# A change to a kernel

A Trainium2 kernel in Tile. Each change is traced through the code before it is run; then its result is given, and at the end why.

## The reference

~~~python
import numpy as np
import jax
import jax.numpy as jnp
def _softmax(x, axis=-1):
    return jax.nn.softmax(x, axis=axis)
def _gelu(x):
    return jax.nn.gelu(x, approximate=True)
def _silu(x):
    return jax.nn.silu(x)
def _sigmoid(x):
    return jax.nn.sigmoid(x)
def _layernorm(x, axis=-1, eps=1e-5):
    m = jnp.mean(x, axis=axis, keepdims=True)
    v = jnp.var(x, axis=axis, keepdims=True)
    return (x - m) / jnp.sqrt(v + eps)
def _scatter_add(tgt, idx, src, axis=0):
    return tgt.at[idx].add(src)
def _segment_sum(src, seg, n):
    return jax.ops.segment_sum(src, seg, n)
kernel_name = 'mk_rec_standalone_d1_rec_c7bc2d'
def setup_inputs(seed: int = 0):
    np.random.seed(seed)
    _w = jnp.asarray
    def _rec_inputs():
        import jax
        import jax.numpy as jnp
        _rk = jax.random.key(seed)
        r_xi = -0.00246261 + 1.0015 * jax.random.normal(jax.random.fold_in(_rk, 1), (1024, 39, 16), jnp.float32)
        r_xj = -0.00224831 + 0.998178 * jax.random.normal(jax.random.fold_in(_rk, 2), (1024, 39, 16), jnp.float32)
        return r_xi, r_xj
    r_xi, r_xj = _rec_inputs()
    def _L0_rec_setup():
        import jax, jax.numpy as jnp
        import numpy as np
        B, F0, F1, E, C = (256, 39, 39, 16, 1)
        _ROWS, _COLS = np.tril_indices(F1, k=-1)
        I = _ROWS.shape[0]
        BN_EPS = 1e-05
        key = jax.random.key(seed)
        k1, k2, k3 = jax.random.split(key, 3)
        xi = jax.random.normal(k1, (B, F0, E), dtype=jnp.float32)
        xj = jax.random.normal(k2, (B, F1, E), dtype=jnp.float32)
        bound = float(np.sqrt(6.0 / (E + E)))
        W = jax.random.uniform(k3, (C, E, E), dtype=jnp.float32, minval=-bound, maxval=bound)
        gamma = jnp.ones((I,), dtype=jnp.float32)
        beta = jnp.zeros((I,), dtype=jnp.float32)
        return {'xi': xi, 'xj': xj, 'W': W, 'gamma': gamma, 'beta': beta}
    _L0_rec_all = _L0_rec_setup()
    _L0_rec_in = {k: v for k, v in _L0_rec_all.items() if k in ('W', 'gamma', 'beta', )}
    del _L0_rec_all
    return {
        "r_xi": r_xi,
        "r_xj": r_xj,
        "L0_rec_W": _L0_rec_in["W"],
        "L0_rec_gamma": _L0_rec_in["gamma"],
        "L0_rec_beta": _L0_rec_in["beta"],
    }
def reference(r_xi, r_xj, L0_rec_W, L0_rec_gamma, L0_rec_beta):
    import jax
    import jax.numpy as jnp
    def _L0_rec_ref(xi, xj, W, gamma, beta):
        import jax, jax.numpy as jnp
        import numpy as np
        B, F0, F1, E, C = (256, 39, 39, 16, 1)
        _ROWS, _COLS = np.tril_indices(F1, k=-1)
        I = _ROWS.shape[0]
        BN_EPS = 1e-05
        rows = jnp.asarray(_ROWS)
        cols = jnp.asarray(_COLS)
        cross = xj[:, rows, :, None] * xi[:, cols, None, :]
        mean = jnp.mean(cross, axis=(0, 2, 3), keepdims=True)
        var = jnp.mean(jnp.square(cross - mean), axis=(0, 2, 3), keepdims=True)
        normed = (cross - mean) * jax.lax.rsqrt(var + BN_EPS)
        normed = normed * gamma[None, :, None, None] + beta[None, :, None, None]
        out = normed[:, :, None, :, :] * W[None, None, :, :, :]
        return jnp.transpose(out, (0, 2, 1, 3, 4))
    y = _L0_rec_ref(r_xi, r_xj, L0_rec_W, L0_rec_gamma, L0_rec_beta)
    return y
~~~

## The kernel

This version passes the check below.

~~~python
from contextlib import ExitStack
import concourse.bass as bass
import concourse.tile as tile
from concourse import mybir
from concourse._compat import with_exitstack
F32 = mybir.dt.float32
AF = mybir.ActivationFunctionType
ALU = mybir.AluOpType
AX = mybir.AxisListType
BN_EPS = 1e-5
VECTOR_ROW = 6
T = 2
PIECE = 14
POOL_I = 4
POOL_SHARE = 0.13
DEV_ON_VECTOR = ((2, 1), (4, 1), (6, 1))
ROW_GROUPS = ((19, 25), (13, 19), (25, 31), (7, 13), (31, 37), (1, 7), (37, 39))
@with_exitstack
def tile_pair_outer_batchnorm(
    ctx: ExitStack,
    tc: tile.TileContext,
    xi: bass.AP,
    xj: bass.AP,
    w: bass.AP,
    gamma: bass.AP,
    beta: bass.AP,
    out: bass.AP,
):
    nc = tc.nc
    P = nc.NUM_PARTITIONS
    NB, F, E = xi.shape
    NT = NB // P
    EE = E * E
    NP = F * (F - 1) // 2
    first = [r * (r - 1) // 2 for r in range(F)]
    cpool = ctx.enter_context(tc.tile_pool(name="cpool", bufs=1))
    xi_sb = cpool.tile([P, NT, F, E], F32, name="xi_sb")
    xj_sb = cpool.tile([P, NT, F, E], F32, name="xj_sb")
    w_sb = cpool.tile([P, 1, EE], F32, name="w_sb")
    st_sb = cpool.tile([P, 2, NP], F32, name="st_sb")
    s_sb = st_sb[:, 0:1].unsqueeze(3)
    t_sb = st_sb[:, 1]
    xi_v = xi.rearrange("(p t) f e -> p t f e", t=NT)
    xj_v = xj.rearrange("(p t) f e -> p t f e", t=NT)
    out_v = out.rearrange("(p t) o n i j -> p t (o n i j)", t=NT)
    TS = 2
    for t0 in range(0, NT, TS):
        nc.sync.dma_start(xj_sb[:, t0 : t0 + TS], xj_v[:, t0 : t0 + TS])
        nc.scalar.dma_start(xi_sb[:, t0 : t0 + TS], xi_v[:, t0 : t0 + TS])
    with tc.tile_pool(name="stat", bufs=1) as st, tc.tile_pool(
        name="dev", bufs=3
    ) as devp, tc.tile_pool(name="ps", bufs=1, space=bass.MemoryType.PSUM) as psp, tc.tile_pool(
        name="psx", bufs=3, space=bass.MemoryType.PSUM
    ) as psx:
        nc.gpsimd.dma_start(w_sb[:, 0, :], w.rearrange("o i j -> (o i j)").partition_broadcast(P))
        g_sq = st.tile([F, F], F32, name="g_sq")
        b_sq = st.tile([F, F], F32, name="b_sq")
        nc.vector.memset(g_sq, 0.0)
        nc.vector.memset(b_sq, 0.0)
        for r in range(1, F):
            n0 = first[r]
            nc.sync.dma_start(g_sq[r : r + 1, 0:r], gamma[n0 : n0 + r].unsqueeze(0))
            nc.scalar.dma_start(b_sq[r : r + 1, 0:r], beta[n0 : n0 + r].unsqueeze(0))
        ones = st.tile([P, P], F32, name="ones")
        nc.gpsimd.memset(ones, 1.0)
        eye = st.tile([F, F], F32, name="eye")
        nc.gpsimd.affine_select(
            out=eye, in_=ones[0:F, 0:F], compare_op=ALU.is_equal, fill=0.0, base=0,
            pattern=[[-1, F]], channel_multiplier=1,
        )
        total = st.tile([P, NT, 2, F], F32, name="total")
        fa = st.tile([P, NT, 2, F], F32, name="fa")
        fb = st.tile([P, NT, 2 * F + 1], F32, name="fb")
        nc.gpsimd.memset(fb[:, :, 2 * F : 2 * F + 1], 1.0)
        shift = st.tile([P, 2, F], F32, name="shift")
        shift_r = st.tile([F, 1], F32, name="shift_r")
        ps_s = psp.tile([P, 512], F32, name="ps_s")
        ps_r = psp.tile([P, 512], F32, name="ps_r")
        ps_g = [psp.tile([P, 512], F32, name=f"ps_g{k}") for k in range(3)]
        k_s = 1.0 / (TS * P * E)
        def sums(t0):
            for x, src in enumerate((xj_sb, xi_sb)):
                nc.vector.tensor_reduce(
                    total[:, t0 : t0 + TS, x], src[:, t0 : t0 + TS], AX.X, ALU.add
                )
        def shifts():
            for t in range(TS):
                nc.tensor.matmul(
                    ps_s[:, 0 : 2 * F],
                    ones,
                    total[:, t].rearrange("p x f -> p (x f)"),
                    start=t == 0,
                    stop=t == TS - 1,
                )
            for t in range(TS):
                nc.tensor.matmul(
                    ps_r[0:F, 0:1], total[:, t, 0], ones[:, 0:1], start=t == 0, stop=t == TS - 1
                )
            nc.scalar.activation(
                shift.rearrange("p x f -> p (x f)"), ps_s[:, 0 : 2 * F], AF.Copy, scale=k_s
            )
            nc.scalar.activation(shift_r, ps_r[0:F, 0:1], AF.Copy, scale=k_s)
        def squares(t0):
            for x, src in enumerate((xj_sb, xi_sb)):
                dev = devp.tile([P, TS, F, E], F32, tag="dev", name="dev")
                engine = nc.vector if (t0, x) in DEV_ON_VECTOR else nc.gpsimd
                engine.tensor_tensor(
                    dev,
                    src[:, t0 : t0 + TS],
                    shift[:, x : x + 1, :].unsqueeze(3).to_broadcast([P, TS, F, E]),
                    ALU.subtract,
                )
                nc.scalar.activation(dev, dev, AF.Square, scale=0.25)
                to = fa[:, t0 : t0 + TS, 1] if x == 0 else fb[:, t0 : t0 + TS, F : 2 * F]
                nc.vector.tensor_reduce(to, dev, AX.X, ALU.add)
                to = fa[:, t0 : t0 + TS, 0] if x == 0 else fb[:, t0 : t0 + TS, 0:F]
                nc.vector.scalar_tensor_tensor(
                    to,
                    total[:, t0 : t0 + TS, x],
                    1.0 / E,
                    shift[:, x : x + 1, :].to_broadcast([P, TS, F]),
                    ALU.mult,
                    ALU.subtract,
                )
        def gram(t0):
            for t in range(t0, t0 + TS):
                for acc, lhs in zip(ps_g, (fa[:, t, 0], fa[:, t, 1], ones[:, 0:F])):
                    nc.tensor.matmul(
                        acc[0:F, 0 : 2 * F + 1], lhs, fb[:, t], start=t == 0, stop=t == NT - 1
                    )
        sums(0)
        shifts()
        for t0 in range(0, NT, TS):
            squares(t0)
            if t0 + TS < NT:
                sums(t0 + TS)
            gram(t0)
        g1 = st.tile([F, 2 * F + 1], F32, name="g1")
        g2 = st.tile([F, 2 * F + 1], F32, name="g2")
        g3 = st.tile([F, 2 * F + 1], F32, name="g3")
        for to, acc in zip((g1, g2, g3), ps_g):
            nc.scalar.activation(to, acc[0:F, 0 : 2 * F + 1], AF.Copy, scale=1.0 / NB)
        e_ab, e_abb, e_a = g1[:, 0:F], g1[:, F : 2 * F], g1[:, 2 * F : 2 * F + 1]
        e_aab, e_aabb, e_aa = g2[:, 0:F], g2[:, F : 2 * F], g2[:, 2 * F : 2 * F + 1]
        e_b, e_bb = g3[:, 0:F], g3[:, F : 2 * F]
        u, v = shift_r, shift[0:F, 1, :]
        stt = nc.vector.scalar_tensor_tensor
        def small(name):
            return st.tile([F, F], F32, name=name)
        k, q1, q2, var, rstd, inv = (small(n) for n in ("k", "q1", "q2", "var", "rstd", "inv"))
        stq = st.tile([F, 2, F], F32, name="stq")
        mean = small("mean")
        stt(k, e_b, u, e_ab, ALU.mult, ALU.add)
        stt(k, v, e_a, k, ALU.mult, ALU.add)
        stt(mean, v, u, k, ALU.mult, ALU.add)
        stt(q1, e_bb, u, e_abb, ALU.mult, ALU.add)
        nc.vector.tensor_add(q1, q1, e_abb)
        stt(q1, q1, u, e_aabb, ALU.mult, ALU.add)
        stt(q2, e_ab, u, e_aab, ALU.mult, ALU.add)
        nc.vector.tensor_scalar_mul(q2, q2, 2.0)
        stt(q2, v, e_aa, q2, ALU.mult, ALU.add)
        nc.vector.tensor_mul(q2, q2, v)
        nc.vector.tensor_add(q1, q1, q2)
        nc.vector.tensor_mul(k, k, k)
        nc.vector.tensor_sub(q1, q1, k)
        nc.vector.tensor_scalar(var, q1, 0.0, BN_EPS, ALU.max, ALU.add)
        nc.vector.reciprocal(inv, var)
        nc.scalar.activation(rstd, inv, AF.Sqrt)
        nc.vector.tensor_mul(inv, var, rstd)
        nc.vector.tensor_mul(inv, inv, rstd)
        nc.vector.tensor_scalar(inv, inv, -0.5, 1.5, ALU.mult, ALU.add)
        nc.vector.tensor_mul(rstd, rstd, inv)
        nc.vector.tensor_mul(stq[:, 0], rstd, g_sq)
        nc.vector.tensor_mul(mean, mean, stq[:, 0])
        nc.vector.tensor_sub(stq[:, 1], b_sq, mean)
        for r0, r1 in ROW_GROUPS:
            n = r1 - r0
            wide = devp.tile([F, n, 2 * F], F32, tag="wide", name="wide")
            nc.vector.tensor_tensor(
                wide,
                stq.rearrange("p x f -> p (x f)").unsqueeze(1).to_broadcast([F, n, 2 * F]),
                eye[:, r0:r1].unsqueeze(2).to_broadcast([F, n, 2 * F]),
                ALU.mult,
            )
            ps = psx.tile([P, n, 2, F], F32, tag="ps", name="ps")
            nc.tensor.matmul(
                ps.rearrange("p r x f -> p (r x f)"),
                ones[0:F, :],
                wide.rearrange("p r f -> p (r f)"),
                start=True,
                stop=True,
            )
            for r in range(r0, r1):
                nc.scalar.copy(st_sb[:, :, first[r] : first[r] + r], ps[:, r - r0, :, 0:r])
    wpsp = ctx.enter_context(tc.tile_pool(name="wps", bufs=1, space=bass.MemoryType.PSUM))
    w_dve = wpsp.tile([P, 1, EE], F32, name="w_dve")
    nc.scalar.copy(w_dve, w_sb)
    half = T * (F - 1)
    tiles = []
    slot = 0
    mid = (F - 1) // 2
    for t0 in range(0, NT, T):
        tiles.append((mid, t0, slot * half + (t0 // T % 2) * half // 2))
        slot ^= t0 // T % 2
    for r in range(mid + 1, F):
        for t0 in range(0, NT, T):
            tiles.append((r, t0, slot * half))
            if r < F - 1:
                tiles.append((F - 1 - r, t0, slot * half + T * r))
            slot ^= 1
    rows = ctx.enter_context(tc.tile_pool(name="rows", bufs=1))
    scaled = ctx.enter_context(tc.tile_pool(name="scaled", bufs=2))
    y_sb = rows.tile([P, 2 * half, EE], F32, name="y_sb")
    xs_of = {}
    def scale_xi(k):
        r, t0, _ = tiles[k]
        n0 = first[r]
        xs = scaled.tile([P, T, r, E], F32, tag="xs", name=f"xs_{r}_{t0}")
        nc.gpsimd.tensor_tensor(
            xs,
            xi_sb[:, t0 : t0 + T, 0:r, :],
            s_sb[:, :, n0 : n0 + r, :].to_broadcast([P, T, r, E]),
            ALU.mult,
        )
        xs_of[k] = xs
    def products(k):
        r, t0, u = tiles[k]
        xs = xs_of.pop(k)
        y = y_sb[:, u : u + T * r, :].rearrange("p (t n) (i j) -> p t n i j", t=T, i=E)
        for t in range(T):
            if r <= VECTOR_ROW:
                nc.vector.tensor_tensor(
                    y[:, t],
                    xs[:, t].unsqueeze(2).to_broadcast([P, r, E, E]),
                    xj_sb[:, t0 + t, r : r + 1, :].unsqueeze(3).to_broadcast([P, r, E, E]),
                    ALU.mult,
                )
                continue
            for i in range(E):
                scale = xj_sb[:, t0 + t, r, i : i + 1]
                if i < E - POOL_I:
                    nc.scalar.activation(y[:, t, :, i, :], xs[:, t], AF.Copy, scale=scale)
                else:
                    nc.gpsimd.tensor_scalar(
                        y[:, t, :, i, :], xs[:, t], scale, 1.0, ALU.mult, ALU.mult
                    )
    def finish(k):
        r, t0, u = tiles[k]
        n0 = first[r]
        y = y_sb[:, u : u + T * r, :].rearrange("p (t n) e -> p t n e", t=T)
        split = r - (int(r * POOL_SHARE + 0.5) if r > VECTOR_ROW else 0)
        for c in range(split, r):
            nc.gpsimd.tensor_scalar(
                y[:, :, c, :], y[:, :, c, :], t_sb[:, n0 + c : n0 + c + 1], 1.0, ALU.add, ALU.mult
            )
        if split < r:
            nc.gpsimd.tensor_tensor(
                y[:, :, split:r, :],
                y[:, :, split:r, :],
                w_sb.unsqueeze(1).to_broadcast([P, T, r - split, EE]),
                ALU.mult,
            )
        pieces = -(-r // PIECE)
        for q in range(pieces):
            c0, c1 = q * r // pieces, (q + 1) * r // pieces
            for c in range(c0, min(c1, split)):
                nc.vector.scalar_tensor_tensor(
                    y[:, :, c, :],
                    y[:, :, c, :],
                    t_sb[:, n0 + c : n0 + c + 1],
                    w_dve.to_broadcast([P, T, EE]),
                    ALU.add,
                    ALU.mult,
                )
            nc.sync.dma_start(
                out_v[:, t0 : t0 + T, (n0 + c0) * EE : (n0 + c1) * EE],
                y[:, :, c0:c1, :].rearrange("p t n e -> p t (n e)"),
            )
    with tc.manual_schedule():
        scale_xi(0)
        products(0)
        scale_xi(1)
        for k in range(len(tiles)):
            if k + 1 < len(tiles) and tiles[k + 1][0] > VECTOR_ROW:
                products(k + 1)
            if k + 2 < len(tiles):
                scale_xi(k + 2)
            finish(k)
            if k + 1 in xs_of:
                products(k + 1)
_INS = ["r_xi", "r_xj", "L0_rec_W", "L0_rec_gamma", "L0_rec_beta"]
_OUTS = [((1024, 1, 741, 16, 16), "float32")]
def kernel(**inputs):
    import numpy as _np
    import concourse.bacc as _bacc
    import concourse.tile as _tile
    from concourse import mybir as _mybir
    from concourse.bass_utils import run_bass_kernel_spmd as _run
    nc = _bacc.Bacc("TRN2", target_bir_lowering=False, num_devices=1)
    arrays, args = {}, []
    for name in _INS:
        a = _np.ascontiguousarray(inputs[name])
        arrays[f"in_{name}_dram"] = a
        args.append(nc.dram_tensor(f"in_{name}_dram", a.shape, _mybir.dt.from_np(a.dtype), kind="ExternalInput").ap())
    for i, (shape, dtype) in enumerate(_OUTS):
        dt = _mybir.dt.from_np(_np.dtype(dtype))
        args.append(nc.dram_tensor(f"out_{i}_dram", shape, dt, kind="ExternalOutput").ap())
    with _tile.TileContext(nc) as tc:
        tile_pair_outer_batchnorm(tc, *args)
    r = _run(nc, [arrays], core_ids=[0])
    got = tuple(r.results[0][f"out_{i}_dram"] for i in range(len(_OUTS)))
    return got[0]
~~~

## The check

Each version is built for the chip and then run in the instruction-level simulator with its race detector on. The run must end, and the outputs must be finite and agree with the reference within bounds. A version can fail by a data race, a semaphore race, a deadlock, NaN or inf, wrong values, a read of memory that it has not written, or a refusal by the build. The simulator fills memory that was never written with NaN and refuses most reads of bytes that still belong to an earlier tile. Tile gives a tile its slot at its first write; tiles of one tag take their slots in the order in which the code first writes them, while other ready work may be reordered; a deadlock over slots is found when the kernel is built.

## Change 1, to the kernel above

~~~diff
--- before.py
+++ after.py
@@ -8,13 +8,12 @@
 ALU = mybir.AluOpType
 AX = mybir.AxisListType
 BN_EPS = 1e-5
-VECTOR_ROW = 6
 T = 2
 PIECE = 14
+FIRST_PIECES = (0, 3, 9, 19)
 POOL_I = 4
 POOL_SHARE = 0.13
-DEV_ON_VECTOR = ((2, 1), (4, 1), (6, 1))
-ROW_GROUPS = ((19, 25), (13, 19), (25, 31), (7, 13), (31, 37), (1, 7), (37, 39))
+ROW_GROUPS = ((19, 20), (20, 23), (15, 19), (23, 28), (10, 15), (28, 33), (5, 10), (33, 36), (1, 5), (36, 39))
 @with_exitstack
 def tile_pair_outer_batchnorm(
     ctx: ExitStack,
@@ -33,135 +32,270 @@
     EE = E * E
     NP = F * (F - 1) // 2
     first = [r * (r - 1) // 2 for r in range(F)]
+    half = T * (F - 1)
+    mid = (F - 1) // 2
+    tiles = [(mid, t0, t0 // T * half // 2) for t0 in range(0, NT, T)]
+    slot = 0
+    for r in range(mid + 1, F):
+        for t0 in range(0, NT, T):
+            tiles.append((r, t0, slot * half))
+            if r < F - 1:
+                tiles.append((F - 1 - r, t0, slot * half + T * r))
+            slot ^= 1
+    RAW = 2
     cpool = ctx.enter_context(tc.tile_pool(name="cpool", bufs=1))
+    scaled = ctx.enter_context(tc.tile_pool(name="scaled", bufs=2))
+    psp = ctx.enter_context(tc.tile_pool(name="ps", bufs=1, space=bass.MemoryType.PSUM))
+    psx = ctx.enter_context(tc.tile_pool(name="psx", bufs=2, space=bass.MemoryType.PSUM))
     xi_sb = cpool.tile([P, NT, F, E], F32, name="xi_sb")
     xj_sb = cpool.tile([P, NT, F, E], F32, name="xj_sb")
     w_sb = cpool.tile([P, 1, EE], F32, name="w_sb")
     st_sb = cpool.tile([P, 2, NP], F32, name="st_sb")
     s_sb = st_sb[:, 0:1].unsqueeze(3)
     t_sb = st_sb[:, 1]
+    y_sb = cpool.tile([P, 2 * half, EE], F32, name="y_sb")
+    w_dve = psp.tile([P, 1, EE], F32, name="w_dve")
     xi_v = xi.rearrange("(p t) f e -> p t f e", t=NT)
     xj_v = xj.rearrange("(p t) f e -> p t f e", t=NT)
     out_v = out.rearrange("(p t) o n i j -> p t (o n i j)", t=NT)
-    TS = 2
-    for t0 in range(0, NT, TS):
-        nc.sync.dma_start(xj_sb[:, t0 : t0 + TS], xj_v[:, t0 : t0 + TS])
-        nc.scalar.dma_start(xi_sb[:, t0 : t0 + TS], xi_v[:, t0 : t0 + TS])
-    with tc.tile_pool(name="stat", bufs=1) as st, tc.tile_pool(
-        name="dev", bufs=3
-    ) as devp, tc.tile_pool(name="ps", bufs=1, space=bass.MemoryType.PSUM) as psp, tc.tile_pool(
-        name="psx", bufs=3, space=bass.MemoryType.PSUM
-    ) as psx:
+    flat = y_sb.rearrange("p n e -> p (n e)")
+    place = {"dev": half * EE, "rest": (half + half // 2) * EE}
+    stop = {"dev": (half + half // 2) * EE, "rest": 2 * half * EE}
+    def scratch(part, parts, *shape):
+        size = 1
+        for n in shape:
+            size *= n
+        at = place[part]
+        place[part] = at + size
+        assert place[part] <= stop[part]
+        ap = flat[0:parts, at : at + size]
+        if len(shape) == 2:
+            ap = ap.rearrange("p (a b) -> p a b", b=shape[1])
+        elif len(shape) == 3:
+            ap = ap.rearrange("p (a b c) -> p a b c", b=shape[1], c=shape[2])
+        return ap
+    devs = [scratch("dev", P, T, F, E) for _ in range(7)]
+    ones = scratch("rest", P, P)
+    pick = scratch("rest", F, F, P)
+    g_sq = scratch("rest", F, F)
+    b_sq = scratch("rest", F, F)
+    total = scratch("rest", P, NT, 2 * F)
+    fa = scratch("rest", P, NT, 2 * F)
+    fb = scratch("rest", P, NT, 2 * F + 1)
+    shift = scratch("rest", P, 2, F)
+    shift_r = scratch("rest", F, 1)
+    g1, g2, g3 = (scratch("rest", F, 2 * F + 1) for _ in range(3))
+    k, mean, q1, q2, var, rstd, inv = (scratch("rest", F, F) for _ in range(7))
+    stq = scratch("rest", F, 2, F)
+    ps_s = psp.tile([P, 512], F32, name="ps_s")
+    ps_r = psp.tile([P, 512], F32, name="ps_r")
+    ps_g = [psp.tile([P, 512], F32, name=f"ps_g{n}") for n in range(3)]
+    stt = nc.vector.scalar_tensor_tensor
+    def view(n):
+        r, _, u = tiles[n]
+        return y_sb[:, u : u + T * r, :].rearrange("p (t n) e -> p t n e", t=T)
+    def product(n, engine, t, i, src):
+        r, t0, _ = tiles[n]
+        y = view(n).rearrange("p t n (i j) -> p t n i j", j=E)[:, t, :, i, :]
+        scale = xj_sb[:, t0 + t, r, i : i + 1]
+        if engine is nc.scalar:
+            nc.scalar.activation(y, src, AF.Copy, scale=scale)
+        else:
+            engine.tensor_scalar(y, src, scale, 1.0, ALU.mult, ALU.mult)
+    def raw_products(n, engine):
+        r, t0, _ = tiles[n]
+        for t in range(T):
+            for i in range(E):
+                yield lambda t=t, i=i: product(n, engine, t, i, xi_sb[:, t0 + t, 0:r, :])
+    def emit(work, count):
+        for _, step in zip(range(count), work):
+            step()
+    xs_of = {}
+    def scale_xi(n):
+        r, t0, _ = tiles[n]
+        n0 = first[r]
+        xs = scaled.tile([P, T, r, E], F32, tag="xs", name=f"xs_{r}_{t0}")
+        nc.gpsimd.tensor_tensor(
+            xs,
+            xi_sb[:, t0 : t0 + T, 0:r, :],
+            s_sb[:, :, n0 : n0 + r, :].to_broadcast([P, T, r, E]),
+            ALU.mult,
+        )
+        xs_of[n] = xs
+    def products(n):
+        xs = xs_of.pop(n)
+        for t in range(T):
+            for i in range(E):
+                product(n, nc.scalar if i < E - POOL_I else nc.gpsimd, t, i, xs[:, t])
+    def store(n, c0, c1):
+        r, t0, _ = tiles[n]
+        n0 = first[r]
+        nc.sync.dma_start(
+            out_v[:, t0 : t0 + T, (n0 + c0) * EE : (n0 + c1) * EE],
+            view(n)[:, :, c0:c1, :].rearrange("p t n e -> p t (n e)"),
+        )
+    def affine(n):
+        r = tiles[n][0]
+        y = view(n)
+        for c in range(r):
+            s_c = st_sb[:, 0, first[r] + c : first[r] + c + 1]
+            t_c = t_sb[:, first[r] + c : first[r] + c + 1]
+            if c % 2 == 0:
+                nc.scalar.activation(y[:, :, c, :], y[:, :, c, :], AF.Identity, bias=t_c, scale=s_c)
+            else:
+                nc.gpsimd.tensor_scalar(
+                    y[:, :, c, :], y[:, :, c, :], s_c, t_c, ALU.mult, ALU.add
+                )
+    def weigh(n, bounds):
+        y = view(n)
+        for c0, c1 in zip(bounds, bounds[1:]):
+            nc.vector.tensor_tensor(
+                y[:, :, c0:c1, :],
+                y[:, :, c0:c1, :],
+                w_dve.unsqueeze(1).to_broadcast([P, T, c1 - c0, EE]),
+                ALU.mult,
+            )
+            store(n, c0, c1)
+    def bounds(r):
+        pieces = -(-r // PIECE)
+        return tuple(q * r // pieces for q in range(pieces + 1))
+    def finish(n):
+        r = tiles[n][0]
+        n0 = first[r]
+        y = view(n)
+        split = r - int(r * POOL_SHARE + 0.5)
+        for c in range(split, r):
+            nc.gpsimd.tensor_scalar(
+                y[:, :, c, :], y[:, :, c, :], t_sb[:, n0 + c : n0 + c + 1], 1.0, ALU.add, ALU.mult
+            )
+        if split < r:
+            nc.gpsimd.tensor_tensor(
+                y[:, :, split:r, :],
+                y[:, :, split:r, :],
+                w_sb.unsqueeze(1).to_broadcast([P, T, r - split, EE]),
+                ALU.mult,
+            )
+        for c0, c1 in zip(bounds(r), bounds(r)[1:]):
+            for c in range(c0, min(c1, split)):
+                stt(
+                    y[:, :, c, :],
+                    y[:, :, c, :],
+                    t_sb[:, n0 + c : n0 + c + 1],
+                    w_dve.to_broadcast([P, T, EE]),
+                    ALU.add,
+                    ALU.mult,
+                )
+            store(n, c0, c1)
+    with tc.manual_schedule():
+        for t0 in range(0, NT, T):
+            nc.sync.dma_start(xj_sb[:, t0 : t0 + T], xj_v[:, t0 : t0 + T])
+            nc.scalar.dma_start(xi_sb[:, t0 : t0 + T], xi_v[:, t0 : t0 + T])
         nc.gpsimd.dma_start(w_sb[:, 0, :], w.rearrange("o i j -> (o i j)").partition_broadcast(P))
-        g_sq = st.tile([F, F], F32, name="g_sq")
-        b_sq = st.tile([F, F], F32, name="b_sq")
         nc.vector.memset(g_sq, 0.0)
         nc.vector.memset(b_sq, 0.0)
         for r in range(1, F):
-            n0 = first[r]
-            nc.sync.dma_start(g_sq[r : r + 1, 0:r], gamma[n0 : n0 + r].unsqueeze(0))
-            nc.scalar.dma_start(b_sq[r : r + 1, 0:r], beta[n0 : n0 + r].unsqueeze(0))
-        ones = st.tile([P, P], F32, name="ones")
+            nc.sync.dma_start(g_sq[r : r + 1, 0:r], gamma[first[r] : first[r] + r].unsqueeze(0))
+        for r in range(1, F):
+            queue = nc.scalar if r < 13 else nc.sync
+            queue.dma_start(b_sq[r : r + 1, 0:r], beta[first[r] : first[r] + r].unsqueeze(0))
         nc.gpsimd.memset(ones, 1.0)
-        eye = st.tile([F, F], F32, name="eye")
+        nc.gpsimd.memset(fb[:, :, 2 * F : 2 * F + 1], 1.0)
         nc.gpsimd.affine_select(
-            out=eye, in_=ones[0:F, 0:F], compare_op=ALU.is_equal, fill=0.0, base=0,
-            pattern=[[-1, F]], channel_multiplier=1,
+            out=pick, in_=ones[0:F, :].unsqueeze(1).to_broadcast([F, F, P]),
+            compare_op=ALU.is_equal, fill=0.0, base=0,
+            pattern=[[-1, F], [0, P]], channel_multiplier=1,
         )
-        total = st.tile([P, NT, 2, F], F32, name="total")
-        fa = st.tile([P, NT, 2, F], F32, name="fa")
-        fb = st.tile([P, NT, 2 * F + 1], F32, name="fb")
-        nc.gpsimd.memset(fb[:, :, 2 * F : 2 * F + 1], 1.0)
-        shift = st.tile([P, 2, F], F32, name="shift")
-        shift_r = st.tile([F, 1], F32, name="shift_r")
-        ps_s = psp.tile([P, 512], F32, name="ps_s")
-        ps_r = psp.tile([P, 512], F32, name="ps_r")
-        ps_g = [psp.tile([P, 512], F32, name=f"ps_g{k}") for k in range(3)]
-        k_s = 1.0 / (TS * P * E)
+        nc.scalar.copy(w_dve, w_sb)
+        k_s = 1.0 / (T * P * E)
+        batches = range(0, NT, T)
+        sources = (xj_sb, xi_sb)
+        def part(x):
+            return slice(x * F, (x + 1) * F)
         def sums(t0):
-            for x, src in enumerate((xj_sb, xi_sb)):
+            for x in range(2):
                 nc.vector.tensor_reduce(
-                    total[:, t0 : t0 + TS, x], src[:, t0 : t0 + TS], AX.X, ALU.add
+                    total[:, t0 : t0 + T, part(x)], sources[x][:, t0 : t0 + T], AX.X, ALU.add
                 )
-        def shifts():
-            for t in range(TS):
-                nc.tensor.matmul(
-                    ps_s[:, 0 : 2 * F],
-                    ones,
-                    total[:, t].rearrange("p x f -> p (x f)"),
-                    start=t == 0,
-                    stop=t == TS - 1,
-                )
-            for t in range(TS):
-                nc.tensor.matmul(
-                    ps_r[0:F, 0:1], total[:, t, 0], ones[:, 0:1], start=t == 0, stop=t == TS - 1
-                )
-            nc.scalar.activation(
-                shift.rearrange("p x f -> p (x f)"), ps_s[:, 0 : 2 * F], AF.Copy, scale=k_s
-            )
-            nc.scalar.activation(shift_r, ps_r[0:F, 0:1], AF.Copy, scale=k_s)
-        def squares(t0):
-            for x, src in enumerate((xj_sb, xi_sb)):
-                dev = devp.tile([P, TS, F, E], F32, tag="dev", name="dev")
-                engine = nc.vector if (t0, x) in DEV_ON_VECTOR else nc.gpsimd
-                engine.tensor_tensor(
-                    dev,
-                    src[:, t0 : t0 + TS],
-                    shift[:, x : x + 1, :].unsqueeze(3).to_broadcast([P, TS, F, E]),
-                    ALU.subtract,
-                )
-                nc.scalar.activation(dev, dev, AF.Square, scale=0.25)
-                to = fa[:, t0 : t0 + TS, 1] if x == 0 else fb[:, t0 : t0 + TS, F : 2 * F]
-                nc.vector.tensor_reduce(to, dev, AX.X, ALU.add)
-                to = fa[:, t0 : t0 + TS, 0] if x == 0 else fb[:, t0 : t0 + TS, 0:F]
-                nc.vector.scalar_tensor_tensor(
-                    to,
-                    total[:, t0 : t0 + TS, x],
-                    1.0 / E,
-                    shift[:, x : x + 1, :].to_broadcast([P, TS, F]),
-                    ALU.mult,
-                    ALU.subtract,
-                )
+        def deviation(n):
+            t0, x = n // 2 * T, n % 2
+            nc.gpsimd.tensor_tensor(
+                devs[n % 7],
+                sources[x][:, t0 : t0 + T],
+                shift[:, x : x + 1, :].unsqueeze(3).to_broadcast([P, T, F, E]),
+                ALU.subtract,
+            )
+        def square(n):
+            nc.scalar.activation(devs[n % 7], devs[n % 7], AF.Square, scale=0.25)
+        def moments(n):
+            t0, x = n // 2 * T, n % 2
+            to = fb if x else fa
+            at = slice(F, 2 * F)
+            nc.vector.tensor_reduce(to[:, t0 : t0 + T, at], devs[n % 7], AX.X, ALU.add)
+        def means(n):
+            t0, x = n // 2 * T, n % 2
+            to = fb if x else fa
+            stt(
+                to[:, t0 : t0 + T, 0:F],
+                total[:, t0 : t0 + T, part(x)],
+                1.0 / E,
+                ps_u[:, x : x + 1, :].to_broadcast([P, T, F]),
+                ALU.mult,
+                ALU.subtract,
+            )
         def gram(t0):
-            for t in range(t0, t0 + TS):
-                for acc, lhs in zip(ps_g, (fa[:, t, 0], fa[:, t, 1], ones[:, 0:F])):
+            for t in range(t0, t0 + T):
+                for acc, lhs in zip(ps_g, (fa[:, t, 0:F], fa[:, t, F : 2 * F], ones[:, 0:F])):
                     nc.tensor.matmul(
                         acc[0:F, 0 : 2 * F + 1], lhs, fb[:, t], start=t == 0, stop=t == NT - 1
                     )
+        raw0, raw1 = raw_products(0, nc.scalar), raw_products(1, nc.gpsimd)
         sums(0)
-        shifts()
-        for t0 in range(0, NT, TS):
-            squares(t0)
-            if t0 + TS < NT:
-                sums(t0 + TS)
-            gram(t0)
-        g1 = st.tile([F, 2 * F + 1], F32, name="g1")
-        g2 = st.tile([F, 2 * F + 1], F32, name="g2")
-        g3 = st.tile([F, 2 * F + 1], F32, name="g3")
+        emit(raw0, 6)
+        for t in range(T):
+            nc.tensor.matmul(
+                ps_s[:, 0 : 2 * F], ones, total[:, t], start=t == 0, stop=t == T - 1
+            )
+        for t in range(T):
+            nc.tensor.matmul(
+                ps_r[0:F, 0:1], total[:, t, 0:F], ones[:, 0:1], start=t == 0, stop=t == T - 1
+            )
+        nc.scalar.activation(
+            shift.rearrange("p x f -> p (x f)"), ps_s[:, 0 : 2 * F], AF.Copy, scale=k_s
+        )
+        nc.scalar.activation(shift_r, ps_r[0:F, 0:1], AF.Copy, scale=k_s)
+        ps_u = ps_s[:, 2 * F : 4 * F].rearrange("p (x f) -> p x f", x=2)
+        nc.scalar.copy(ps_u, shift)
+        sums(2)
+        for n in range(2 * NT // T):
+            deviation(n)
+        for n in range(2 * NT // T):
+            square(n)
+            emit(raw0, 3 if n < 6 else 2)
+            if n % 2 == 1 and n < 5:
+                sums(n + 3)
+            moments(n)
+            means(n)
+            if n % 2 == 1:
+                gram(n // 2 * T)
+        emit(raw1, 2 * E * T)
         for to, acc in zip((g1, g2, g3), ps_g):
             nc.scalar.activation(to, acc[0:F, 0 : 2 * F + 1], AF.Copy, scale=1.0 / NB)
         e_ab, e_abb, e_a = g1[:, 0:F], g1[:, F : 2 * F], g1[:, 2 * F : 2 * F + 1]
         e_aab, e_aabb, e_aa = g2[:, 0:F], g2[:, F : 2 * F], g2[:, 2 * F : 2 * F + 1]
         e_b, e_bb = g3[:, 0:F], g3[:, F : 2 * F]
         u, v = shift_r, shift[0:F, 1, :]
-        stt = nc.vector.scalar_tensor_tensor
-        def small(name):
-            return st.tile([F, F], F32, name=name)
-        k, q1, q2, var, rstd, inv = (small(n) for n in ("k", "q1", "q2", "var", "rstd", "inv"))
-        stq = st.tile([F, 2, F], F32, name="stq")
-        mean = small("mean")
+        stt(q2, e_ab, u, e_aab, ALU.mult, ALU.add)
         stt(k, e_b, u, e_ab, ALU.mult, ALU.add)
+        nc.vector.tensor_scalar_mul(q2, q2, 2.0)
         stt(k, v, e_a, k, ALU.mult, ALU.add)
+        stt(q2, v, e_aa, q2, ALU.mult, ALU.add)
+        stt(q1, e_bb, u, e_abb, ALU.mult, ALU.add)
+        nc.vector.tensor_mul(q2, q2, v)
+        nc.vector.tensor_add(q1, q1, e_abb)
         stt(mean, v, u, k, ALU.mult, ALU.add)
-        stt(q1, e_bb, u, e_abb, ALU.mult, ALU.add)
-        nc.vector.tensor_add(q1, q1, e_abb)
         stt(q1, q1, u, e_aabb, ALU.mult, ALU.add)
-        stt(q2, e_ab, u, e_aab, ALU.mult, ALU.add)
-        nc.vector.tensor_scalar_mul(q2, q2, 2.0)
-        stt(q2, v, e_aa, q2, ALU.mult, ALU.add)
-        nc.vector.tensor_mul(q2, q2, v)
+        nc.vector.tensor_mul(k, k, k)
         nc.vector.tensor_add(q1, q1, q2)
-        nc.vector.tensor_mul(k, k, k)
         nc.vector.tensor_sub(q1, q1, k)
         nc.vector.tensor_scalar(var, q1, 0.0, BN_EPS, ALU.max, ALU.add)
         nc.vector.reciprocal(inv, var)
@@ -173,121 +307,36 @@
         nc.vector.tensor_mul(stq[:, 0], rstd, g_sq)
         nc.vector.tensor_mul(mean, mean, stq[:, 0])
         nc.vector.tensor_sub(stq[:, 1], b_sq, mean)
-        for r0, r1 in ROW_GROUPS:
-            n = r1 - r0
-            wide = devp.tile([F, n, 2 * F], F32, tag="wide", name="wide")
-            nc.vector.tensor_tensor(
-                wide,
-                stq.rearrange("p x f -> p (x f)").unsqueeze(1).to_broadcast([F, n, 2 * F]),
-                eye[:, r0:r1].unsqueeze(2).to_broadcast([F, n, 2 * F]),
-                ALU.mult,
-            )
-            ps = psx.tile([P, n, 2, F], F32, tag="ps", name="ps")
-            nc.tensor.matmul(
-                ps.rearrange("p r x f -> p (r x f)"),
-                ones[0:F, :],
-                wide.rearrange("p r f -> p (r f)"),
-                start=True,
-                stop=True,
-            )
+        def spread(r0, r1):
+            n0, n1 = first[r0], first[r1 - 1] + r1 - 1
+            ps = psx.tile([P, 512], F32, tag="ps", name="ps")
+            ps_v = ps[:, 0 : 2 * (n1 - n0)].rearrange("p (x n) -> p x n", x=2)
             for r in range(r0, r1):
-                nc.scalar.copy(st_sb[:, :, first[r] : first[r] + r], ps[:, r - r0, :, 0:r])
-    wpsp = ctx.enter_context(tc.tile_pool(name="wps", bufs=1, space=bass.MemoryType.PSUM))
-    w_dve = wpsp.tile([P, 1, EE], F32, name="w_dve")
-    nc.scalar.copy(w_dve, w_sb)
-    half = T * (F - 1)
-    tiles = []
-    slot = 0
-    mid = (F - 1) // 2
-    for t0 in range(0, NT, T):
-        tiles.append((mid, t0, slot * half + (t0 // T % 2) * half // 2))
-        slot ^= t0 // T % 2
-    for r in range(mid + 1, F):
-        for t0 in range(0, NT, T):
-            tiles.append((r, t0, slot * half))
-            if r < F - 1:
-                tiles.append((F - 1 - r, t0, slot * half + T * r))
-            slot ^= 1
-    rows = ctx.enter_context(tc.tile_pool(name="rows", bufs=1))
-    scaled = ctx.enter_context(tc.tile_pool(name="scaled", bufs=2))
-    y_sb = rows.tile([P, 2 * half, EE], F32, name="y_sb")
-    xs_of = {}
-    def scale_xi(k):
-        r, t0, _ = tiles[k]
-        n0 = first[r]
-        xs = scaled.tile([P, T, r, E], F32, tag="xs", name=f"xs_{r}_{t0}")
-        nc.gpsimd.tensor_tensor(
-            xs,
-            xi_sb[:, t0 : t0 + T, 0:r, :],
-            s_sb[:, :, n0 : n0 + r, :].to_broadcast([P, T, r, E]),
-            ALU.mult,
-        )
-        xs_of[k] = xs
-    def products(k):
-        r, t0, u = tiles[k]
-        xs = xs_of.pop(k)
-        y = y_sb[:, u : u + T * r, :].rearrange("p (t n) (i j) -> p t n i j", t=T, i=E)
-        for t in range(T):
-            if r <= VECTOR_ROW:
-                nc.vector.tensor_tensor(
-                    y[:, t],
-                    xs[:, t].unsqueeze(2).to_broadcast([P, r, E, E]),
-                    xj_sb[:, t0 + t, r : r + 1, :].unsqueeze(3).to_broadcast([P, r, E, E]),
-                    ALU.mult,
+                nc.tensor.matmul(
+                    ps_v[:, :, first[r] - n0 : first[r] - n0 + r],
+                    pick[:, r, :],
+                    stq[:, :, 0:r],
+                    start=True,
+                    stop=True,
                 )
-                continue
-            for i in range(E):
-                scale = xj_sb[:, t0 + t, r, i : i + 1]
-                if i < E - POOL_I:
-                    nc.scalar.activation(y[:, t, :, i, :], xs[:, t], AF.Copy, scale=scale)
-                else:
-                    nc.gpsimd.tensor_scalar(
-                        y[:, t, :, i, :], xs[:, t], scale, 1.0, ALU.mult, ALU.mult
-                    )
-    def finish(k):
-        r, t0, u = tiles[k]
-        n0 = first[r]
-        y = y_sb[:, u : u + T * r, :].rearrange("p (t n) e -> p t n e", t=T)
-        split = r - (int(r * POOL_SHARE + 0.5) if r > VECTOR_ROW else 0)
-        for c in range(split, r):
-            nc.gpsimd.tensor_scalar(
-                y[:, :, c, :], y[:, :, c, :], t_sb[:, n0 + c : n0 + c + 1], 1.0, ALU.add, ALU.mult
-            )
-        if split < r:
-            nc.gpsimd.tensor_tensor(
-                y[:, :, split:r, :],
-                y[:, :, split:r, :],
-                w_sb.unsqueeze(1).to_broadcast([P, T, r - split, EE]),
-                ALU.mult,
-            )
-        pieces = -(-r // PIECE)
-        for q in range(pieces):
-            c0, c1 = q * r // pieces, (q + 1) * r // pieces
-            for c in range(c0, min(c1, split)):
-                nc.vector.scalar_tensor_tensor(
-                    y[:, :, c, :],
-                    y[:, :, c, :],
-                    t_sb[:, n0 + c : n0 + c + 1],
-                    w_dve.to_broadcast([P, T, EE]),
-                    ALU.add,
-                    ALU.mult,
-                )
-            nc.sync.dma_start(
-                out_v[:, t0 : t0 + T, (n0 + c0) * EE : (n0 + c1) * EE],
-                y[:, :, c0:c1, :].rearrange("p t n e -> p t (n e)"),
-            )
-    with tc.manual_schedule():
-        scale_xi(0)
-        products(0)
-        scale_xi(1)
-        for k in range(len(tiles)):
-            if k + 1 < len(tiles) and tiles[k + 1][0] > VECTOR_ROW:
-                products(k + 1)
-            if k + 2 < len(tiles):
-                scale_xi(k + 2)
-            finish(k)
-            if k + 1 in xs_of:
-                products(k + 1)
+            nc.scalar.copy(st_sb[:, :, n0:n1], ps_v)
+        spread(*ROW_GROUPS[0])
+        affine(0)
+        weigh(0, FIRST_PIECES)
+        scale_xi(2)
+        spread(*ROW_GROUPS[1])
+        spread(*ROW_GROUPS[2])
+        affine(1)
+        weigh(1, bounds(tiles[1][0]))
+        for group in ROW_GROUPS[3:]:
+            spread(*group)
+        for n in range(1, len(tiles)):
+            if n + 1 < len(tiles):
+                products(n + 1)
+            if n + 2 < len(tiles):
+                scale_xi(n + 2)
+            if n >= RAW:
+                finish(n)
 _INS = ["r_xi", "r_xj", "L0_rec_W", "L0_rec_gamma", "L0_rec_beta"]
 _OUTS = [((1024, 1, 741, 16, 16), "float32")]
 def kernel(**inputs):
~~~

### Trace

1. The hunks, in the diff's order.
 - Constants: `VECTOR_ROW` and `DEV_ON_VECTOR` go, `FIRST_PIECES` comes, and `ROW_GROUPS` has nine groups.
 - Setup: `tiles` is built early. `y_sb` moves into `cpool`. Pools are `scaled` (2), `ps` (1) and `psx` (2). The statistics buffers become `scratch` views of `y_sb`.
 - Helpers: `raw_products`, `emit`, `affine`, `weigh` and `finish`.
 - Body: all of it is under `tc.manual_schedule()`. DMAs, `pick`, `sums`, `deviation`/`square`/`moments`/`means`, `gram` and the two raw streams change.
 - Tail: `spread` replaces `wide`; tiles 0 and 1 use `affine` and `weigh`, later ones `products` and `finish`.

2. SBUF bytes per partition. `xi_sb` and `xj_sb` are 8·39·16·4 = 19968 each, `w_sb` 1024, `st_sb` 2·741·4 = 5928, `y_sb` 152·256·4 = 155648, and `scaled` 2·(2·38·16·4) = 9728. The sum is 212264. The Trainium skill's SBUF page leaves about 208 KiB, about 212,800, after the DMA scratch, so about 500 bytes remain, and rounding `st_sb` up to 5952 still fits. The old kernel held this same set in its last phase.

3. PSUM banks. `w_dve`, `ps_s`, `ps_r` and three `ps_g` take six, and `psx` takes two: eight of eight.

4. Scratch regions. "dev" starts at row 76 and holds 38·256 = 9728 elements; seven devs take 7·1248 = 8736. "rest" starts at row 114: 128 + 4992 + 78 + 624 + 624 + 632 + 78 + 1 + 237 + 273 + 78 = 7745, below 9728. Tiles 0 and 1 lie at u = 0 and 38, rows 0–75, so no scratch view touches them. Tiles 2 and 3 (u = 76, 114) reuse the scratch rows after its last reads in program order.

5. Do the raw streams cover tiles 0 and 1? `raw_products` yields T·E = 32 steps, t outer and i inner. `emit` uses `zip(range(count), work)`; the range is polled first, so no step is lost between calls. For `raw1`, `emit(raw1, 2 * E * T)` asks for 64 and all 32 run.
 For `raw0`, the first call is `emit(raw0, 6)`. The loop runs n = 0..7, since 2·8//2 = 8, with `emit(raw0, 3 if n < 6 else 2)`. Trips 0..5 give 18, trips 6 and 7 give 4. The total is 6 + 18 + 4 = 28, not 32.

6. Is there another drain of `raw0`? After the loop stand `emit(raw1, ...)`, the g copies, the `stt` chain, `spread`, `affine(0)`. The five lines elided between the hunks are the old ones from the `AF.Sqrt` activation to `nc.vector.tensor_mul(rstd, rstd, inv)`, and none emits products. Steps 28..31 are therefore never issued: t = 1, i = 12, 13, 14, 15 of tile 0. In `view(0)` these are elements 192..255 of each of the 19 pairs at t = 1, i.e. y_sb rows 19..37.

7. Who else writes those bytes before their first read? Scratch begins at row 76 and tile 1 at row 38. `affine(0)` is the next access: for c = 0 it runs `nc.scalar.activation(y[:, :, c, :], y[:, :, c, :], AF.Identity, bias=t_c, scale=s_c)`, whose input takes both t and all 256 elements. It reads 64 elements that no instruction wrote. For c = 1 the GpSimd `tensor_scalar` does the same. `y_sb` is allocated once, so no older tile's data lies there; the bytes are as the simulator filled them. This happens on every schedule.

8. Ring of seven devs with eight deviations. `for n in range(2 * NT // T): deviation(n)` finishes emission before any `square`. n = 7 uses `devs[0]`, as n = 0 did. Could the tracker make 7 wait for `square(0)`? That instruction is later in program order, so it instead waits for deviation 7. `devs[0]` then holds xi at t0 = 6 when `square(0)` and `moments(0)` want xj at t0 = 0, and `square(7)` squares an already squared value. The second moments are wrong but finite and ordered: a second fault, visible only in the values.

9. Remaining statistics. `sums(2)` precedes the loop, `sums(4)` comes at n = 1 and `sums(6)` at n = 3, each ahead of its `means`. `ps_u` is written by `nc.scalar.copy(ps_u, shift)` after the shift is formed; `means` then has one PSUM tensor input and one from SBUF, within the limit the Trainium skill's PSUM page gives for VectorE. `fb`'s last column is filled with 1.0 before `gram`.

10. `spread`. The widest group is (28, 33): 2·(528 − 378) = 300 columns, below 512. Several `start=True` matmuls share a bank, but each is a complete group on disjoint columns; the skill's PSUM page says `first_mm` clears bits, not data, so earlier results survive. `pick[p, r, :]` is 1 where p = r, so each matmul copies row r of `stq` to all partitions.

11. Slots. `scale_xi(2)` needs pairs 171..189, written by group (19, 20). At n = 1 come `products(2)` and `scale_xi(3)`; at n = 2 `products(3)`, `scale_xi(4)`, `finish(2)`. Each third `xs` waits for reads issued earlier, so no cycle forms. The `ps` tiles alternate with their copy issued before the next reuse.

12. Weighing. Space, banks and slots close. Two faults stand. The short count for `raw0`, 28 of 32, makes `affine(0)` read unwritten bytes during the run; the reused `devs[0]` would show only in the final comparison. The unwritten read is met first and on every schedule. The fill is NaN, so the symptom could also be reported as NaN, but the event itself is a read of memory never written. The forecast is a failure there.

Verdict before the run: it reads memory that it has not written, or goes out of bounds (chance of passing: 3 in 100).

### Result

The version read memory that it had not written, or went out of bounds.

~~~text
RuntimeError: Attempt to read data for sbuf tensor y_sb_71 (id: 10) accessed memory that's partially uninitialized
~~~

## Trying a fix

Steps 5 to 7 found this fault: the partially uninitialized tensor `y_sb_71` is `y_sb`, read by `affine(0)` after `raw0` issued 28 of 32 steps. The loop must issue 26. Step 8's reuse of `devs[0]` before `square(0)` and `moments(0)` needs mending too.

~~~diff
--- before.py
+++ after.py
@@ -267,12 +267,14 @@
         nc.scalar.copy(ps_u, shift)
         sums(2)
-        for n in range(2 * NT // T):
+        for n in range(7):
             deviation(n)
         for n in range(2 * NT // T):
             square(n)
-            emit(raw0, 3 if n < 6 else 2)
+            emit(raw0, 4 if n < 2 else 3)
             if n % 2 == 1 and n < 5:
                 sums(n + 3)
             moments(n)
+            if n + 7 < 2 * NT // T:
+                deviation(n + 7)
             means(n)
             if n % 2 == 1:
~~~

The counts become 6 + 2·4 + 6·3 = 32, so every element of tile 0 is written before `affine(0)`. Deviation 7 now follows `moments(0)`, the last read of `devs[0]`, and precedes `square(7)`; GpSimd waits there for work that needs only earlier deviations, so no cycle forms. No space is added. What remains is a hidden fault in values or ordering, since the first run stopped before the final comparison. Chance of passing: 87 in 100.

The patched version passed the check.

The pass confirms that the full count removes the unwritten read and that the values agree; the patched version was not run on a chip. It cures both faults. The hunks were not run apart, so neither is proven alone. Given up is the emission of deviation 7 ahead of `square(0)`. Other places: `emit(raw0, 10)` before the loop, and an eighth dev of 1248 elements in "rest", where 7745 of 9728 are taken.

## Why change 1 failed

The rule that an input must be fully written is the checker's. A generator step that is never drawn emits nothing. Before the change, `products` ran both whole loops over t and i for each tile with r above `VECTOR_ROW`, and wrote `y[:, t]` whole for each t of the others, so no count could fall short.

The second fault has another rule: a reused buffer takes its writes in program order, and a later write must stand after the last read of the old data. Before the change each `dev` was a new tile, used up within its own trip of `squares`.

A chip would be harmed too (not run): by the code, `affine(0)`, `weigh(0, FIRST_PIECES)` and `store` carry whatever the unwritten bytes hold into the output, and the second moments of xj at t0 = 0 and of xi at t0 = 6 would be summed from the wrong values.

The trace in hindsight. The forecast was right. Step 5 decided it with the count 28, step 6 found no further drain, and step 7 found no other writer.

Step 1 holds a false statement. It says "`ROW_GROUPS` has nine groups"; the tuple from `(19, 20)` to `(36, 39)` holds ten. Nothing later rests on it.

Step 6 leans on five lines left out of the diff, which are the unchanged ones of the passing kernel.

Step 8 names a second fault, which the code bears out. The first run stopped without testing it, and the patched version mends it together with the first, so no run showed it alone.

To carry over. When a change doles out a generator's steps through counted calls such as `emit`, add up the counts over every trip and compare them with the number of steps before the first full read of the buffer. When it reuses a ring of buffers, check that each new write stands after the last read of the old data.
